# A change to a kernel

A Trainium2 kernel in raw Bass. Each change is traced through the code before it is run; then its result is given, and at the end why.

## The inputs

The reference program's inputs, by name, type and shape:

~~~text
x: float32 [8, 256, 256]
cond_8: float32 [8, 8]
L0_cond_skill_gate: float32 [8, 256, 1024]
L0_cond_skill_up: float32 [8, 256, 1024]
L0_cond_skill_down: float32 [8, 1024, 256]
L0_cond_shared_gate: float32 [256, 1024]
L0_cond_shared_up: float32 [256, 1024]
L0_cond_shared_down: float32 [1024, 256]
L0_attn_in_proj_weight: float32 [768, 256]
L0_attn_in_proj_bias: float32 [768]
L0_attn_out_w: float32 [256, 256]
L0_attn_out_b: float32 [256]
L0_cond2_W_base: float32 [256, 256]
L0_cond2_b_base: float32 [256]
L0_cond2_As: float32 [8, 16, 256]
L0_cond2_Bs: float32 [8, 256, 16]
L0_ffn_Ws1: float32 [256, 1024]
L0_ffn_bs1: float32 [1024]
L0_ffn_Ws2: float32 [512, 256]
L0_ffn_bs2: float32 [256]
L0_ffn_We1: float32 [12, 256, 1536]
L0_ffn_be1: float32 [12, 1536]
L0_ffn_We2: float32 [12, 768, 256]
L0_ffn_be2: float32 [12, 256]
L0_ffn_Wr: float32 [256, 12]
L0_ffn_br: float32 [12]
~~~

## The kernel

This version passes the check below. Parts that the changes do not touch are left out, as marked.

~~~python
from contextlib import ExitStack
import numpy as np
import concourse.bass as bass
from concourse import mybir
F32 = mybir.dt.float32
F32R = mybir.dt.float32r
I32 = mybir.dt.int32
U32 = mybir.dt.uint32
ALU = mybir.AluOpType
ACT = mybir.ActivationFunctionType
AX_X = mybir.AxisListType.X
ds = bass.ds
P = 128
B, S, D = 8, 256, 256
T = B * S
C = D // P
TT = T // P
COND_E, COND_I, COND_K = 8, 1024, 2
PAIR = 2 * P
# ... lines 20 to 22 left out
COND_PAIRS = COND_I // PAIR
# ... lines 24 to 27 left out
SGP = S // SG
GRP = 16
NG = SGP // GRP
SGT = SGP * B
LR = 16
LORA_SCALE = 2.0
E, HS, HR = 12, 512, 768
TAU = 1.5
ES = 256
# ... lines 37 to 39 left out
BLK = 512
NB = T // BLK
C_ID, C_MASK, C_HEADS = 0, P, 2 * P
# ... lines 43 to 52 left out
S_W, S_ROW, S_N = D, D + 1, D + 2
V_BQ, V_BK, V_OB, V_BB, V_BA, V_BG, V_W = 0, 2, 4, 6, 8, 12, 16
R_BV, R_BS2, R_BR, R_W = 0, D, 2 * D, 2 * D + E
W_QKV, W_O, W_B, W_A, W_L, W_W = 0, 1536, 2048, 2560, 2816, 3072
class Chip:
    def __init__(self, ins, out):
        self.xT = ins["xT"]
# ... lines 60 to 71 left out
def stage_cond(nc, k):
    with ExitStack() as ctx:
# ... lines 74 to 77 left out
        def sem(name):
            return ctx.enter_context(nc.semaphore("a_" + name))
        RING = 4
        NQ = 2 * MLPS * COND_PAIRS
        BQ = NQ // 2
        XP = COND_PAIRS * COND_K
# ... lines 84 to 101 left out
        w_hi = sb("w_hi", [P, RING + COND_PAIRS, CHUNK], F32R)
        w_lo = sb("w_lo", [P, RING + COND_PAIRS, CHUNK], F32R)
        x_raw = [sb(f"x_raw{i}", [P, C, S]) for i in range(2)]
        x_hi = [sb(f"x_hi{i}", [P, C, S], F32R) for i in range(2)]
        x_lo = [sb(f"x_lo{i}", [P, C, S], F32R) for i in range(2)]
        g_act = [sb(f"g_act{i}", [P, 2 * S]) for i in range(2)]
        hid = [sb(f"hid{i}", [P, 2 * S]) for i in range(2)]
        h_hi = [sb(f"h_hi{i}", [P, 2 * S], F32R) for i in range(2)]
        h_lo = [sb(f"h_lo{i}", [P, 2 * S], F32R) for i in range(2)]
        ps_g = [ps(f"ps_g{i}", [P, 2 * S]) for i in range(2)]
        ps_u = [ps(f"ps_u{i}", [P, 2 * S]) for i in range(2)]
        ps_d = [ps(f"ps_d{i}", [P, C, S]) for i in range(2)]
# ... lines 114 to 118 left out
        rows_in = sem("rows_in")
        w_bc = sem("w_bc")
        w_col_ok = sem("w_col_ok")
        raw_in = [sem(f"raw_in{i}") for i in range(RING)]
        x_in = [sem(f"x_in{i}") for i in range(2)]
        w_hi_ok = sem("w_hi_ok")
        w_lo_ok = sem("w_lo_ok")
        x_hi_ok = sem("x_hi_ok")
        x_lo_ok = sem("x_lo_ok")
        gu_ok = sem("gu_ok")
        gelu_ok = sem("gelu_ok")
        hid_ok = sem("hid_ok")
        h_hi_ok = sem("h_hi_ok")
        h_lo_ok = sem("h_lo_ok")
        down_ok = sem("down_ok")
        c_ok = sem("c_ok")
        par_in = sem("par_in")
        empty = sem("empty")
        x_out = sem("x_out")
        ident1 = sb("ident1", [1, P])
        U = ES // P
        slots = sb("slots", [P, U, S_N])
        block = ctx.enter_context(nc.Block())
        @block.sync
# ... lines 143 to 158 stand in the diff
                    at = half * XP + n
                    sp.wait_ge(w_lo_ok, it * (6 * XP) + 3 * (at + 1))
                    sp.dma_start(w_raw[n % RING][:, :], k.cond_w[ds(e, 1), n % COND_PAIRS].rearrange("e p n -> (e p) n")
                                 ).then_inc(raw_in[n % RING], 16)
            def next_x(b, half):
                sp.wait_ge(x_lo_ok, b - 1)
                sp.dma_start(x_raw[half][:, :, :], k.xT[:, :, ds(b * S, S)]).then_inc(x_in[half], 16)
            with sp.Fori(0, STEPS - 1) as it:
                for half in range(2):
                    expert = [sp.value_load(i_row[0:1, ds(it * 4 + half * 2 + j, 1)], min_val=0, max_val=COND_E - 1)
                              for j in range(COND_K)]
                    batch(it, half)
                    next_x(it * 2 + half + 2, half)
            for half in range(2):
                b = 2 * (STEPS - 1) + half
                expert = [sp.value_load(i_row[0:1, 2 * b + j:2 * b + j + 1], min_val=0, max_val=COND_E - 1)
                          for j in range(COND_K)]
                batch(STEPS - 1, half)
            sp.wait_ge(par_in, 64)
        @block.gpsimd
        def _(pool):
            pool.wait_ge(route, 12)
            pool.dma_start(w_row[0:1, :].rearrange("o (b m) -> o b m", b=B), wk3[:, :]).then_inc(rows_in, 16)
            pool.dma_start(i_row[0:1, :].rearrange("o (b m) -> o b m", b=B), top_i[:, 0:COND_K]).then_inc(rows_in, 16)
# ... lines 183 to 185 left out
            pool.tensor_copy(slots[:, :, S_ROW:S_N].bitcast(U32), k.head_sb[:, C_PAD:C_HEAD].unsqueeze(2)
                             ).then_inc(empty, 1)
            pool.wait_ge(empty, 2)
            x_v = k.x_slots.rearrange("(t u p) d -> p t u d", u=U, p=P)
# ... lines 190 to 192 left out
            pool.dma_start(k.out[T:T + ES, :].rearrange("(u p) d -> p u d", p=P), slots[:, :, 0:D]).then_inc(x_out, 16)
            pool.wait_ge(x_out, 16 * NT + 16)
        @block.scalar
        def _(act):
# ... lines 197 to 199 left out
            def weight_heads(slot, raw, landed):
                act.wait_ge(raw_in[raw], landed)
                for i in range(3):
                    act.activation(w_hi[:, slot, i * PIECE:(i + 1) * PIECE],
                                   w_raw[raw][:, i * PIECE:(i + 1) * PIECE], ACT.Copy).then_inc(w_hi_ok, 1)
            def x_heads(half, landed):
                act.wait_ge(x_in[half], landed)
                act.activation(x_hi[half][:, :, :], x_raw[half][:, :, :], ACT.Copy).then_inc(x_hi_ok, 1)
            weight_heads(RING, 0, 16)
            x_heads(0, 16)
            for m in range(1, COND_PAIRS):
                weight_heads(RING + m, m, 16)
            def step(it, last):
                for q in range(NQ):
# ... lines 214 to 218 left out
                    act.activation(h_hi[q % 2][:, :], hid[q % 2][:, :], ACT.Copy).then_inc(h_hi_ok, 1)
# ... lines 220 to 230 left out
        def _(dve):
# ... lines 232 to 236 left out
            dve.sem_inc(hid_ok, 2)
            dve.sem_inc(c_ok, 2)
# ... lines 239 to 258 left out
            def x_tails(half, b):
                dve.wait_ge(x_hi_ok, b + 1)
                dve.tensor_tensor(x_lo[half][:, :, :], x_raw[half][:, :, :], x_hi[half][:, :, :].bitcast(F32),
# ... lines 262 to 264 left out
            for m in range(1, COND_PAIRS):
# ... lines 266 to 269 left out
            def step(it, last):
                for q in range(NQ):
                    half, ql = divmod(q, BQ)
                    m = ql // COND_PAIRS
# ... lines 274 to 282 left out
                    if 0 <= n < XP:
                        weight_tails(n % RING, n % RING, it * (6 * XP) + 3 * (COND_PAIRS + half * XP + n))
# ... lines 285 to 295 left out
        def _(pe):
            pe.sem_inc(down_ok, 2)
            def gate_up(it, q):
# ... lines 299 to 301 left out
                if ql >= COND_PAIRS:
                    n = ql - COND_PAIRS
                    slot = n % RING
                    pe.wait_ge(w_lo_ok, it * (6 * XP) + 3 * (COND_PAIRS + half * XP + n + 1))
# ... lines 306 to 309 left out
                for dst, off in ((ps_g[q % 2], 0), (ps_u[q % 2], PIECE)):
                    for i in range(2):
                        for c in range(C):
                            cols = slice(off + c * PAIR + i * P, off + c * PAIR + (i + 1) * P)
                            wh, wl = w_hi[:, slot, cols], w_lo[:, slot, cols]
                            o = dst[:, i * S:(i + 1) * S]
# ... lines 316 to 319 left out
            def down(it, q):
                half, ql = divmod(q, BQ)
                slot = (ql - COND_PAIRS) % RING if ql >= COND_PAIRS else RING + ql
# ... lines 323 to 325 left out
                for d in range(C):
                    for i in range(2):
                        cols = slice(2 * PIECE + i * D + d * P, 2 * PIECE + i * D + (d + 1) * P)
                        wh, wl = w_hi[:, slot, cols], w_lo[:, slot, cols]
                        hh, hl = h_hi[q % 2][:, i * S:(i + 1) * S], h_lo[q % 2][:, i * S:(i + 1) * S]
# ... lines 331 to 337 left out
            pe.wait_ge(rows_in, 32)
# ... lines 339 to 347 left out
def span(start, n):
    return slice(start, start + n) if isinstance(start, int) else ds(start, n)
# ... lines 350 to 353 left out
def stage_attention(nc, k):
    with ExitStack() as ctx:
# ... lines 356 to 359 left out
        def sem(name):
            return ctx.enter_context(nc.semaphore("b_" + name))
        ROWS = 32
        NJ = P // ROWS
        NS = NG * NJ
# ... lines 365 to 374 left out
        x_raw = sb("x_raw", [P, C, B, SGP])
        qq = sb("qq", [P, C, SGT])
        qm = [sb(f"qm{i}", [P, C, 2, P]) for i in range(2)]
# ... lines 378 to 397 left out
        x_in = sem("x_in")
# ... lines 399 to 402 left out
        qm_ok = [sem(f"qm{o}_ok") for o in range(2)]
# ... lines 404 to 429 left out
        def _(sp):
            sp.dma_start(sh_raw[:, :], k.shared_w[0]).then_inc(sh_in, 16)
            sp.dma_start(k.cst[:, :], k.consts).then_inc(cst_in, 16)
            x_v = k.xT.rearrange("p c (b s) -> p c b s", b=B)
            with sp.Fori(0, SG) as it:
                sp.wait_ge(x2_ok, it * 2 + 2)
                for c in range(C):
                    sp.dma_start(x_raw[:, c, :, :], x_v[:, c, :, ds(it * SGP, SGP)]).then_inc(x_in, 16)
# ... lines 438 to 442 left out
        def block_of(it, c):
            return grouped(k.c_sb[:, :, c, span(it * SGP, SGP)])
# ... lines 445 to 455 left out
        def _(pool):
            pool.sem_inc(sm_lo_ok, 2)
            pool.sem_inc(alo_ok, 2)
# ... lines 459 to 475 left out
                                   ).then_inc(alo_ok, 1)
            def step(it, last):
                for n in range(NS):
                    pool.wait_ge(sm_hi_ok, it * NS + n + 1)
                    pool.tensor_tensor(sm_lo[n % 4][:, :, :], sm[n % 2][:, :, :], sm_hi[n % 4][:, :, :].bitcast(F32),
                                       ALU.subtract).then_inc(sm_lo_ok, 1)
                    if n >= 2 * NJ + LAG and (n - LAG) % NJ == 0:
                        attended_tails(it, (n - LAG) // NJ - 2)
                attended_tails(it, NG - 2)
                attended_tails(it, NG - 1)
                if not last:
                    value_tails(it + 1)
            value_tails(0)
            with pool.Fori(0, SG - 1) as it:
                step(it, False)
            step(SG - 1, True)
        @block.scalar
        def _(act):
            def c_heads(it):
                for c in range(C):
                    act.activation(by_group(c_hi[:, c, :]), block_of(it, c), ACT.Copy).then_inc(c_hi_ok, 1)
# ... lines 497 to 509 stand in the diff
                masked(it, 0)
                masked(it, 1)
                for e in range(C):
                    act.wait_ge(pj_ok, it * 8 + e + 3)
                    act.activation(kk[:, e, :], ps_a[e][:, :], ACT.Relu, bias=k.vec_sb[:, V_BK + e:V_BK + e + 1]
                                   ).then_inc(qk_ok, 1)
            def value_heads(it):
                for g in range(NG):
                    act.wait_ge(v_ok, it * NG + g + 1)
                    for o in range(2):
                        ins = act.activation(v_hi[:, g, :, o, o * HD:(o + 1) * HD], v_raw[:, g, :, o, :], ACT.Copy)
                    ins.then_inc(v_hi_ok, 1)
            def numerators(it, g):
                act.wait_ge(pv_ok, it * NS + (g + 1) * NJ + 4)
                act.wait_ge(n_ok, it * NG + g + 1)
                for j in range(NJ):
                    ins = act.activation(num[j * ROWS:(j + 1) * ROWS, :, :],
                                         ps_o[g % 2][0:ROWS, j, :, :], ACT.Copy)
                ins.then_inc(num_ok, 1)
            def attended_heads(it, g):
                act.wait_ge(n_ok, it * NG + g + 2)
                act.activation(at_hi[:, :, g * P:(g + 1) * P], an[g % 2][:, :, :], ACT.Copy).then_inc(ahi_ok, 1)
            def step(it, last):
                for n in range(NS):
                    act.wait_ge(m_ok, it * NS + n + 3)
                    act.wait_ge(pv_ok, it * NS + n + 1)
                    act.activation(sm_hi[n % 4][:, :, :], sm[n % 2][:, :, :], ACT.Copy).then_inc(sm_hi_ok, 1)
                    if n + 2 < NS:
                        act.wait_ge(s_ok, it * NS + n + 2)
                        masked(it, n + 2)
# ... lines 540 to 546 left out
                    if last and n < LATE:
# ... lines 548 to 550 left out
                        act.activation(hi, raw, ACT.Copy).then_inc(late_hi_ok, 1)
# ... lines 552 to 564 left out
            for i in range(WN // BLK):
                cols = slice(i * BLK, (i + 1) * BLK)
                act.activation(w_hi[:, cols], k.attn_raw[:, cols], ACT.Copy).then_inc(w_hi_ok, 1)
            queries_keys(0)
            act.wait_ge(ones_ok, 1)
            value_heads(0)
            with act.Fori(0, SG - 1) as it:
                step(it, False)
            step(SG - 1, True)
        @block.vector
        def _(dve):
            dve.sem_inc(m_ok, 2)
            dve.sem_inc(n_ok, 1)
            dve.sem_inc(den_ok, 2)
            dve.sem_inc(x2_ok, 2)
            dve.sem_inc(qm_ok[1], 1)
            mask = k.head_sb[:, C_MASK:C_MASK + P].unsqueeze(1).broadcast_to([P, 4, P])
            def c_tails(it):
                for c in range(C):
                    dve.wait_ge(c_hi_ok, it * 2 + c + 1)
                    dve.tensor_tensor(by_group(c_lo[:, c, :]), block_of(it, c), by_group(c_hi[:, c, :]).bitcast(F32),
                                      ALU.subtract).then_inc(c_lo_ok, 1)
            def masked(it, n):
                g, j = divmod(n, NJ)
                head = C_HEADS + 2 * j + 1
                dve.tensor_scalar(qm[n % 2][:, :, 1, :], qq[:, :, g * P:(g + 1) * P], k.head_sb[:, head:head + 1],
                                  None, ALU.mult).then_inc(qm_ok[1], 1)
# ... lines 592 to 598 stand in the diff
                    dve.wait_ge(pj_ok, it * 8 + g + 5)
                    dve.tensor_tensor(v_raw[:, g, :, :, :].rearrange("p h o d -> p (h o d)"), ps_a[g % 2][:, 0:D],
                                      k.rows_sb[:, R_BV:R_BV + D], ALU.add).then_inc(v_ok, 1)
            def norm(it, g, part):
                if part == 0:
                    dve.wait_ge(pv_ok, it * NS + (g + 1) * NJ + 4)
                if part < 2:
                    for j in (2 * part, 2 * part + 1):
                        ins = dve.tensor_scalar(den[j * ROWS:(j + 1) * ROWS, :, :], ps_o[g % 2][ROWS:VW, j, :, :],
                                                EPS, None, ALU.max)
                    if part == 1:
                        ins.then_inc(den_ok, 1)
                    return
                if part == 2:
                    dve.wait_ge(den_ok, it * NG + g + 3)
                dve.reciprocal(rec[:, part - 2, :], den[:, part - 2, :]).then_inc(rec_ok, 1)
                if part == 3:
                    dve.wait_ge(rec_ok, it * (2 * NG) + 2 * g + 2)
                    dve.wait_ge(num_ok, it * NG + g + 3)
                    dve.wait_ge(alo_ok, it * NG + g + 1)
                    dve.tensor_tensor(an[g % 2][:, :, :], num[:, :, :], rec[:, :, :], ALU.mult).then_inc(n_ok, 1)
            def step(it, last):
                for n in range(NS):
                    dve.wait_ge(s_ok, it * NS + n + 2)
# ... lines 623 to 629 stand in the diff
                    if not last and n == 3:
                        c_tails(it + 1)
                    if last and n < LATE:
                        dve.wait_ge(late_hi_ok, n + 1)
                        hi, lo, raw = late_piece(n)
                        dve.tensor_tensor(lo, raw, hi.bitcast(F32), ALU.subtract).then_inc(late_lo_ok, 1)
                for m in range(NS - NJ - LAG, NS - 4):
                    norm(it, *divmod(m, 4))
                if not last:
                    first_masked(it + 1)
                for part in range(4):
                    norm(it, NG - 1, part)
                if not last:
                    values(it + 1)
                dve.wait_ge(x_in, it * 32 + 32)
                for e in range(C):
                    dve.wait_ge(o_ok, it * 2 + e + 3)
                    dve.tensor_tensor(grouped(k.x2[:, e, :, span(it * SGP, SGP)]), by_group(o_tmp[e][:, :]),
                                      grouped(x_raw[:, e, :, :]), ALU.add).then_inc(x2_ok, 1)
            dve.memset(frame[:, :, :], 0.0).then_inc(zero_ok, 1)
            dve.wait_ge(zero_ok, 1)
            for o in range(2):
# ... lines 652 to 668 left out
        def _(pe):
            pe.sem_inc(s_ok, 1)
            pe.sem_inc(pv_ok, 4)
            pe.sem_inc(o_ok, 2)
            pe.sem_inc(num_ok, 2)
            def query_key(it, n):
                e, base = n % 2, (n // 2) * D
# ... lines 676 to 678 left out
                else:
                    pe.wait_ge(qk_ok, it * 4 + n - 1)
                for c in range(C):
                    cols = slice(c * 3 * D + base + e * P, c * 3 * D + base + (e + 1) * P)
                    mm = three(pe, ps_a[n % 2][:, :], w_hi[:, cols], w_lo[:, cols], c_hi[:, c, :], c_lo[:, c, :],
                               c == 0, c == C - 1)
                mm.then_inc(pj_ok, 1)
            def value(it, g):
                if g < 2:
                    pe.wait_ge(qk_ok, it * 4 + g + 3)
                else:
                    pe.wait_ge(v_ok, it * NG + g - 1)
                tok = slice(g * P, (g + 1) * P)
                for c in range(C):
                    cols = slice(c * 3 * D + 2 * D, (c + 1) * 3 * D)
                    mm = three(pe, ps_a[g % 2][:, 0:D], c_hi[:, c, tok], c_lo[:, c, tok], w_hi[:, cols], w_lo[:, cols],
                               c == 0, c == C - 1)
                mm.then_inc(pj_ok, 1)
            def scores(it, n):
                g, j = divmod(n, NJ)
                tok = slice(g * P, (g + 1) * P)
# ... lines 700 to 706 stand in the diff
                                   start=True, stop=True)
                mm.then_inc(s_ok, 1)
            def pv(it, n):
                g, j = divmod(n, NJ)
                if j == 0:
                    pe.wait_ge(num_ok, it * NG + g + 1)
                    pe.wait_ge(den_ok, it * NG + g + 1)
                    pe.wait_ge(v_lo_ok, it * NG + g + 1)
                pe.wait_ge(sm_lo_ok, it * NS + n + 3)
                for e in range(C):
                    for o in range(2):
                        s, pair = 2 * e + o, e * (H // 4) + j
                        out = ps_o[g % 2][:, j, e, :]
                        vh, vl = v_hi[:, g, pair, o, :], v_lo[:, g, pair, o, :]
                        pe.matmul(out, vh, sm_hi[n % 4][:, s, :], start=(j % 2 == 0 and s == 0), stop=False,
                                  skip_group_check=True)
                        pe.matmul(out, vh, sm_lo[n % 4][:, s, :], start=False, stop=False, skip_group_check=True)
                        mm = pe.matmul(out, vl, sm_hi[n % 4][:, s, :], start=False, stop=(o == 1),
                                       skip_group_check=True)
                mm.then_inc(pv_ok, 1)
            def output(it, last):
                pe.wait_ge(alo_ok, it * NG + NG + 2)
                for e in range(C):
                    if not last:
                        pe.wait_ge(v_ok, it * NG + NG + NG - 1 + e)
                    for c in range(C):
                        cols = slice(W_O + c * D + e * P, W_O + c * D + (e + 1) * P)
# ... lines 734 to 736 left out
            def step(it, last):
                for n in range(NS):
# ... lines 739 to 744 left out
                pv(it, NS - 3)
                if not last:
                    query_key(it + 1, 1)
                pv(it, NS - 2)
                pv(it, NS - 1)
# ... lines 750 to 767 left out
def stage_lora(nc, k):
    with ExitStack() as ctx:
# ... lines 770 to 773 left out
        def sem(name):
            return ctx.enter_context(nc.semaphore("c_" + name))
        A0, L0 = W_A - W_B, W_L - W_B
        U = BLK // P
# ... lines 778 to 785 left out
        y = sb("y", [P, C, BLK])
        logit = sb("logit", [P, U, E])
        lt = sb("lt", [P, U, E])
        top = sb("top", [P, U, 8])
        top_i = sb("top_i", [P, U, 8], U32)
        idx = sb("idx", [P, U, 2])
        ps_h = ps("ps_h", [P, BLK])
        ps_y = [ps(f"ps_y{i}", [P, BLK]) for i in range(C)]
        ps_l = ps("ps_l", [P, U, E])
        ps_t = [ps(f"ps_t{i}", [P, 2, D]) for i in range(2)]
        par_in = sem("par_in")
        lw_ok = sem("lw_ok")
        x_hi_ok = sem("x_hi_ok")
        x_lo_ok = sem("x_lo_ok")
        h_ok = sem("h_ok")
        ha_ok = sem("ha_ok")
        ha_hi_ok = sem("ha_hi_ok")
        ha_lo_ok = sem("ha_lo_ok")
        ym_ok = sem("ym_ok")
        y_ok = sem("y_ok")
        y_hi_ok = sem("y_hi_ok")
        y_lo_ok = sem("y_lo_ok")
# ... lines 808 to 814 stand in the diff
        def _(sp):
            sp.dma_start(lora_raw[:, :], k.lora_w).then_inc(par_in, 16)
            sp.dma_start(router[:, :, :], k.router).then_inc(par_in, 16)
        def cols_of(it):
            return span(it * BLK, BLK)
        def x2_of(it, c):
            return k.x2[:, c, it * 2:it * 2 + 2, :].rearrange("p b s -> p (b s)")
        @block.gpsimd
        def _(pool):
            pool.sem_inc(y_lo_ok, 2)
            with pool.Fori(0, NB) as it:
                for o in range(C):
                    pool.wait_ge(y_hi_ok, it * 2 + o + 1)
                    cols = ds(it * BLK, BLK)
                    pool.tensor_tensor(k.y_lo[:, o, cols], y[:, o, :], k.y_hi[:, o, cols].bitcast(F32), ALU.subtract
                                       ).then_inc(y_lo_ok, 1)
        @block.scalar
        def _(act):
            def x_heads(it):
                for c in range(C):
                    act.activation(x_hi[:, c, cols_of(it)], x2_of(it, c), ACT.Copy).then_inc(x_hi_ok, 1)
            def hidden_heads(it):
                act.wait_ge(ha_ok, it * 2 + 2)
                act.activation(ha_hi[:, :], ha[:, :], ACT.Copy).then_inc(ha_hi_ok, 1)
            def outputs(it):
                for o in range(C):
                    act.wait_ge(ym_ok, it * 2 + o + 1)
                    act.wait_ge(y_lo_ok, it * 2 + o + 1)
                    act.activation(y[:, o, :], ps_y[o][:, :], ACT.Identity, bias=k.vec_sb[:, V_BB + o:V_BB + o + 1]
                                   ).then_inc(y_ok, 1)
# ... lines 845 to 850 stand in the diff
            x_heads(NB - 1)
# ... lines 852 to 863 stand in the diff
                    dve.tensor_tensor(x_lo[:, c, cols_of(it)], x2_of(it, c), x_hi[:, c, cols_of(it)].bitcast(F32),
                                      ALU.subtract).then_inc(x_lo_ok, 1)
            def hidden(it):
                dve.wait_ge(h_ok, it + 1)
                for b in range(2):
                    cols = slice(b * S, (b + 1) * S)
                    dve.tensor_scalar(ha[:, cols], ps_h[:, cols], lora_w[:, span(it * 2 + b, 1)], None, ALU.mult
                                      ).then_inc(ha_ok, 1)
                dve.wait_ge(ha_hi_ok, it + 1)
                dve.tensor_tensor(ha_lo[:, :], ha[:, :], ha_hi[:, :].bitcast(F32), ALU.subtract).then_inc(ha_lo_ok, 1)
# ... lines 874 to 882 stand in the diff
                dve.tensor_tensor(logit[:, :, :], ps_l[:, :, :],
                                  k.rows_sb[:, R_BR:R_BR + E].unsqueeze(1).broadcast_to([P, U, E]), ALU.add
                                  ).then_inc(route, 1)
                dve.wait_ge(route, it * R + 1)
                dve.tensor_scalar(lt[:, :, :], logit[:, :, :], 1.0 / TAU, None, ALU.mult).then_inc(lg_ok, 1)
                dve.wait_ge(lg_ok, it + 2)
                turned(it)
                for u in range(U):
                    ins = dve.max(top[:, u, :], lt[:, u, :])
                ins.then_inc(route, 1)
                dve.wait_ge(route, it * R + 2)
                dve.tensor_tensor(k.dif[:, tiles], top[:, :, 1], top[:, :, 0], ALU.subtract)
                for u in range(U):
                    ins = dve.max_index(top_i[:, u, :], top[:, u, :], lt[:, u, :])
                ins.then_inc(route, 1)
                dve.wait_ge(route, it * R + 3)
                dve.tensor_copy(idx[:, :, :], top_i[:, :, 0:2]).then_inc(route, 1)
                dve.wait_ge(route, it * R + 4)
                iota = k.cst[:, C_IOTA:C_IOTA + E].unsqueeze(1).broadcast_to([P, U, E])
                for j in range(2):
                    dve.tensor_tensor(k.one_hot[j][:, tiles, :], iota, idx[:, :, j:j + 1].broadcast_to([P, U, E]),
                                      ALU.is_equal)
# ... lines 905 to 912 left out
            with dve.Fori(0, NB - 1) as it:
                hidden(it + 1)
                choices(it)
            choices(NB - 1)
        @block.tensor
        def _(pe):
            def base(it):
# ... lines 920 to 923 left out
                               x_lo[:, c, cols_of(it)], c == 0, c == C - 1)
                mm.then_inc(h_ok, 1)
                for o in range(C):
                    if not (isinstance(it, int) and it == 0):
                        pe.wait_ge(y_ok, it * 2 + o - 1)
                    for c in range(C):
                        cols = slice(c * D + o * P, c * D + (o + 1) * P)
                        three(pe, ps_y[o][:, :], k.lora_hi[:, cols], k.lora_lo[:, cols], x_hi[:, c, cols_of(it)],
                                   x_lo[:, c, cols_of(it)], c == 0, False)
            def lora(it):
                pe.wait_ge(ha_lo_ok, it + 1)
                for o in range(C):
                    cols = slice(L0 + o * P, L0 + (o + 1) * P)
                    three(pe, ps_y[o][:, :], k.lora_hi[:, cols], k.lora_lo[:, cols], ha_hi[:, :], ha_lo[:, :], False,
                          True).then_inc(ym_ok, 1)
            def finish(it):
                pe.wait_ge(y_ok, it * 2 + 2)
                pe.wait_ge(lg_ok, it + 1)
                for u in range(U):
                    for c in range(C):
                        mm = pe.matmul(ps_l[:, u, :], y[:, c, u * P:(u + 1) * P], router[:, c, :],
# ... lines 945 to 951 stand in the diff
                            mm = pe.transpose(ps_t[i][:, u, c * P:(c + 1) * P], y[:, c, tok],
                                              k.head_sb[:, C_ID:C_ID + P])
                    mm.then_inc(t_ok, 1)
            base(0)
            lora(0)
            pe.wait_ge(par_in, 32)
            with pe.Fori(0, NB - 1) as it:
                base(it + 1)
                finish(it)
                lora(it + 1)
            finish(NB - 1)
def stage_route(nc, k):
    with ExitStack() as ctx:
        def sb(name, shape, dt=F32):
            return ctx.enter_context(nc.sbuf_tensor("d_" + name, shape, dt))
        def ps(name, shape, dt=F32):
            return ctx.enter_context(nc.psum_tensor("d_" + name, shape, dt))
        def sem(name):
            return ctx.enter_context(nc.semaphore("d_" + name))
        NI = HS // P
        U = BLK // P
# ... lines 973 to 976 left out
        both = sb("both", [P, TT, E])
# ... lines 978 to 981 left out
        tiles = sb("tiles", [P, E])
# ... lines 983 to 992 left out
        x_raw = sb("x_raw", [P, C, BLK])
        base = [sb(f"base{i}", [P, 2, D]) for i in range(2)]
# ... lines 995 to 1003 left out
        ps_o = [ps(f"ps_o{i}", [P, 2, D]) for i in range(2)]
        ps_r = [ps(f"ps_r{i}", [P, TT, E]) for i in range(2)]
        x_in = sem("x_in")
# ... lines 1007 to 1023 left out
        def _(sp):
            out_v = k.out[0:T, :].rearrange("(t p) d -> p t d", p=P)
            def load(it):
                for c in range(C):
                    sp.dma_start(x_raw[:, c, :], k.x2[:, c, span(it * 2, 2), :].rearrange("p b s -> p (b s)")
                                 ).then_inc(x_in, 16)
            def store(it):
                for i in range(2):
                    sp.wait_ge(base_ok, it * 2 + i + 3)
                    sp.dma_start(out_v[:, span(it * U + 2 * i, 2), :], base[i][:, :, :]).then_inc(base_out[i], 16)
            for i in range(2):
                sp.sem_inc(base_out[i], 16)
            load(0)
            with sp.Fori(0, NB - 1) as it:
# ... lines 1038 to 1040 left out
            store(NB - 1)
            for i in range(2):
                sp.wait_ge(base_out[i], 16 * NB + 16)
        @block.gpsimd
        def _(pool):
            pool.wait_ge(pos_ok, 2)
            for n in range(TT):
                for j in range(2):
                    pool.indirect_dma_start(out=k.x_slots, out_offset=bass.IndirectOffsetOnAxis(ap=pos[j][:, n:n + 1], axis=0),
                                            in_=k.y_nat[j][:, n, :], in_offset=None).then_inc(moved, 16)
            pool.wait_ge(moved, 16 * 2 * TT)
        @block.scalar
        def _(act):
            act.activation(ex[:, :], k.dif[:, :], ACT.Exp).then_inc(exped, 1)
            with act.Fori(0, NB) as it:
                for i in range(NI):
# ... lines 1057 to 1061 left out
                    act.activation(h_hi[i % 2][:, :], hid[i % 2][:, :], ACT.Copy).then_inc(h_hi_ok, 1)
        @block.vector
        def _(dve):
# ... lines 1065 to 1069 left out
            dve.sem_inc(hid_ok, 2)
            dve.sem_inc(base_ok, 2)
# ... lines 1072 to 1076 left out
            for j, gate in enumerate((gate0, gate1)):
                dve.tensor_copy(k.y_nat[j][:, :, S_W:S_ROW], gate[:, :].unsqueeze(2))
                dve.tensor_copy(k.y_nat[j][:, :, S_ROW:S_N].bitcast(U32), cst[:, C_TOK:C_TOK + TT].unsqueeze(2))
# ... lines 1080 to 1086 left out
            then(dve.tensor_reduce(tiles[:, :], more[:, :, :], AX_X, ALU.add))
            then(dve.tensor_tensor_scan(tend[:, :], cst[:, C_ONE:C_ONE + E], tiles[:, :], 0.0, ALU.mult, ALU.add))
            then(dve.tensor_tensor(tbeg[:, :], tend[:, :], tiles[:, :], ALU.subtract))
# ... lines 1090 to 1104 left out
            with dve.Fori(0, NB) as it:
# ... lines 1106 to 1113 left out
                for i in range(2):
                    dve.wait_ge(base_out[i], it * 16 + 16)
                    dve.tensor_tensor(base[i][:, :, :], ps_o[i][:, :, :],
                                      rows[:, R_BS2:R_BS2 + D].unsqueeze(1).broadcast_to([P, 2, D]), ALU.add
                                      ).then_inc(base_ok, 1)
        @block.tensor
        def _(pe):
            pe.sem_inc(down_ok, 2)
            def act_gate(it, i):
                j, t = divmod(i, ITP)
                pe.wait_ge(hid_ok, it * NI + i + 1)
                tok = span((it + i // NI) * BLK, BLK)
                i, j = i % NI, j % (NI // ITP)
                for dst, off in ((ps_a[i % 2], 0), (ps_g[i % 2], PIECE)):
                    for c in range(C):
                        cols = slice(off + c * PAIR + t * P, off + c * PAIR + (t + 1) * P)
                        wh, wl = w_hi[:, j, cols], w_lo[:, j, cols]
                        pe.matmul(dst[:, :], wh, k.y_hi[:, c, tok], start=(c == 0), stop=False)
                        pe.matmul(dst[:, :], wh, k.y_lo[:, c, tok], start=False, stop=False)
                        mm = pe.matmul(dst[:, :], wl, k.y_hi[:, c, tok], start=False, stop=(c == C - 1))
                mm.then_inc(ag_ok, 1)
            def down(it, i):
                j, t = divmod(i, ITP)
                pe.wait_ge(h_lo_ok, it * NI + i + 1)
                cols = slice(2 * PIECE + t * D, 2 * PIECE + (t + 1) * D)
                wh, wl = w_hi[:, j, cols], w_lo[:, j, cols]
                for u in range(U):
                    tok = slice(u * P, (u + 1) * P)
                    hh, hl = h_hi[i % 2][:, tok], h_lo[i % 2][:, tok]
                    o = ps_o[u // 2][:, u % 2, :]
                    last = i == NI - 1
                    pe.matmul(o, hh, wh, start=False, stop=False, skip_group_check=True)
                    pe.matmul(o, hh, wl, start=False, stop=False, skip_group_check=True)
                    mm = pe.matmul(o, hl, wh, start=False, stop=last, skip_group_check=True)
                mm.then_inc(down_ok, 1)
            def residual(it):
                pe.wait_ge(x_in, it * 32 + 32)
                pe.wait_ge(base_ok, it * 2 + 2)
                for u in range(U):
                    for c in range(C):
                        mm = pe.matmul(ps_o[u // 2][:, u % 2, c * P:(c + 1) * P], x_raw[:, c, u * P:(u + 1) * P],
# ... lines 1155 to 1166 stand in the diff
                        act_gate(it, i + 1)
                    if i == 0:
                        residual(it)
                    down(it, i)
            with pe.Fori(0, NB - 1) as it:
                step(it, False)
            step(NB - 1, True)
def stage_experts(nc, k):
    with ExitStack() as ctx:
        def sb(name, shape, dt=F32):
            return ctx.enter_context(nc.sbuf_tensor("e_" + name, shape, dt))
        def ps(name, shape, dt=F32):
            return ctx.enter_context(nc.psum_tensor("e_" + name, shape, dt))
        def sem(name):
            return ctx.enter_context(nc.semaphore("e_" + name))
        NP = FFN_PAIRS
        RING = 2 * NP
        NQ = 2 * NP
        STEPS = NT // 2
        U = ES // P
        assert NT == 2 * STEPS + 1
# ... lines 1188 to 1190 left out
        ident = k.head_sb[:, C_ID:C_ID + P]
        b1 = sb("b1", [P, RING, B1])
        b2 = [sb(f"b2_{i}", [P, D]) for i in range(2)]
        x_raw = [sb(f"x_raw{i}", [P, U, S_N]) for i in range(2)]
        wgt = [sb(f"wgt{i}", [P, U]) for i in range(2)]
        row = [sb(f"row{i}", [P, U], U32) for i in range(2)]
        b2w = [sb(f"b2w{i}", [P, U, D]) for i in range(2)]
# ... lines 1198 to 1203 left out
        yo = [sb(f"yo{i}", [P, U, D]) for i in range(2)]
        ps_a = [ps(f"ps_a{i}", [P, 2, ES]) for i in range(2)]
        ps_g = [ps(f"ps_g{i}", [P, 2, ES]) for i in range(2)]
        ps_o = [ps(f"ps_o{i}", [P, U, D]) for i in range(2)]
        ps_t = ps("ps_t", [P, C, ES])
        raw_in = [sem(f"raw_in{i}") for i in range(RING)]
        b_in = [sem(f"b_in{i}") for i in range(2)]
        x_in = [sem(f"x_in{i}") for i in range(2)]
# ... lines 1212 to 1214 left out
        t_ok = sem("t_ok")
# ... lines 1216 to 1230 left out
        x_v = k.x_slots.rearrange("(t u p) d -> p t u d", u=U, p=P)
# ... lines 1232 to 1239 left out
        def is_last(it, q, tiles=1):
            return isinstance(it, int) and it == STEPS - 1 and q >= NP + NQ - tiles * NP
# ... lines 1242 to 1244 left out
        def _(sp):
            def tile(it, half):
                t = it * 2 + half
                tt = span(t, 1)
                e = sp.value_load(k.tile_e[0:1, tt], min_val=0, max_val=E - 1)
                sp.wait_ge(meta_ok, t + 1)
                sp.dma_start(x_raw[half][:, :, :], x_v[:, tt, :, :].rearrange("p o u d -> p (o u) d")
                             ).then_inc(x_in[half], 16)
# ... lines 1253 to 1262 left out
        def _(pool):
            pool.sem_inc(wd_lo_ok, RING)
            pool.sem_inc(meta_ok, 2)
            pool.sem_inc(yo_free, 2)
            def bias(it, half):
                e = pool.value_load(k.tile_e[0:1, span(it * 2 + half, 1)], min_val=0, max_val=E - 1)
                pool.dma_start(b2[half % 2][:, :], k.be2[ds(e, 1), :].broadcast_to([P, D])
                               ).then_inc(b_in[half % 2], 16)
            def may_take(it, half):
                pool.wait_ge(x_in[half % 2], it * 16 + 16 * (1 + half // 2))
                pool.wait_ge(t_ok, it * 2 + half + 3)
            def take(it, half):
                b = half % 2
                pool.tensor_copy(wgt[b][:, :].unsqueeze(2), x_raw[b][:, :, S_W:S_ROW])
                pool.tensor_copy(row[b][:, :].unsqueeze(2), x_raw[b][:, :, S_ROW:S_N].bitcast(U32)
# ... lines 1278 to 1282 left out
            def weighted_bias(it, half):
                b = half % 2
                for u in range(U):
# ... lines 1286 to 1289 left out
            def add(it, half):
                b = half % 2
                for u in range(U):
# ... lines 1293 to 1301 left out
            def pair(it, q):
# ... lines 1303 to 1321 left out
                if j == 2 and not is_first(it, q):
                    pool.sem_inc(yo_free, 1)
# ... lines 1324 to 1335 left out
        def _(act):
            def weight_heads(slot, landed, pieces=range(3)):
                act.wait_ge(raw_in[slot], landed)
                for i in pieces:
                    cols = slice(i * PIECE, (i + 1) * PIECE)
                    act.activation(w_hi[:, slot, cols], w_raw[slot][:, cols], ACT.Copy).then_inc(w_hi_ok, 1)
            def x_heads(it, half):
                act.wait_ge(t_ok, it * 2 + half + 3)
                act.activation(x_hi[half % 2][:, :, :], ps_t[:, :, :], ACT.Copy).then_inc(x_hi_ok, 1)
            def pair(it, q):
# ... lines 1346 to 1355 left out
                for i in range(2):
                    act.wait_ge(hid_ok, it * (2 * NQ) + 2 * q + i + 5)
                    act.activation(h_hi[q % 2][:, i, :], hid[q % 2][:, i, :], ACT.Copy).then_inc(h_hi_ok, 1)
# ... lines 1359 to 1367 left out
        def _(dve):
            dve.sem_inc(x_lo_ok, 1)
            dve.sem_inc(hid_ok, 4)
            dve.sem_inc(yo_ok, 2)
# ... lines 1372 to 1378 left out
            def x_tails(it, half):
                dve.wait_ge(x_hi_ok, it * 2 + half + 1)
                dve.tensor_tensor(x_lo[half % 2][:, :, :], ps_t[:, :, :], x_hi[half % 2][:, :, :].bitcast(F32),
                                  ALU.subtract).then_inc(x_lo_ok, 1)
            def copy_out(it, half):
# ... lines 1384 to 1387 left out
                for u in range(U):
# ... lines 1389 to 1414 left out
        def _(pe):
            pe.sem_inc(t_ok, 2)
            pe.sem_inc(down_ok, 2)
            def turn(it, half):
                pe.wait_ge(x_in[half % 2], it * 16 + 16 * (1 + half // 2))
                pe.wait_ge(x_lo_ok, it * 2 + half + 1)
                for u in range(U):
                    for c in range(C):
                        mm = pe.transpose(ps_t[:, c, u * P:(u + 1) * P], x_raw[half % 2][:, u, c * P:(c + 1) * P], ident)
                mm.then_inc(t_ok, 1)
# ... lines 1425 to 1438 left out
            def down(it, q):
# ... lines 1440 to 1444 left out
                for i in range(2):
                    pe.wait_ge(h_lo_ok, it * (2 * NQ) + 2 * q + i + 1)
                    cols = slice(2 * PIECE + i * D, 2 * PIECE + (i + 1) * D)
                    wh, wl = w_hi[:, slot, cols], w_lo[:, slot, cols]
                    for u in range(U):
# ... lines 1450 to 1465 left out
def program(nc, ins, out):
# ... lines 1467 to 1470 left out
    with ExitStack() as ctx:
# ... lines 1472 to 1474 left out
        k.head_sb = sb("head_sb", [P, C_HEAD])
        with ExitStack() as inner:
# ... lines 1477 to 1481 left out
            k.c_sb = sb("c_sb", [P, B, C, S])
            stage_cond(nc, k)
            k.cst = sb("cst", [P, C_W])
            k.x2 = sb("x2", [P, C, B, S])
# ... lines 1486 to 1490 left out
            k.y_nat = [sb(f"y_nat{j}", [P, TT, S_N]) for j in range(2)]
# ... lines 1492 to 1516 left out
def packed(**i):
# ... lines 1518 to 1526 left out
    cond = [mlp(g[e], u[e], d[e], COND_PAIRS) for e in range(COND_E)]
    cond.append(mlp(f["L0_cond_shared_gate"], f["L0_cond_shared_up"], f["L0_cond_shared_down"], COND_PAIRS))
# ... lines 1529 to 1531 left out
    bs = f["L0_cond2_Bs"].transpose(0, 2, 1).reshape(P, D)
    ffn = np.stack([mlp(w1[e][:, :HR], w1[e][:, HR:], w2[e], FFN_PAIRS) for e in range(E)])
    rows = np.concatenate([qkv_b[2 * D:], f["L0_ffn_bs2"], f["L0_ffn_br"]])
    arrays = {
        "xT": halves(f["x"].reshape(T, D).T),
# ... lines 1537 to 1541 left out
        "attn_w": cat(halves(f["L0_attn_in_proj_weight"].T), halves(f["L0_attn_out_w"].T),
                      halves(f["L0_cond2_W_base"].T), halves(f["L0_cond2_As"].reshape(P, D).T), bs),
        "vec": cat(col(qkv_b[:D]), col(qkv_b[D:2 * D]), col(f["L0_attn_out_b"]), col(f["L0_cond2_b_base"]),
# ... lines 1545 to 1552 left out
def kernel(**inputs):
# ... lines 1554 to 1557 left out
    ins = {n: nc.dram_tensor("in_" + n, a.shape, F32, kind="ExternalInput").ap() for n, a in arrays.items()}
    out = nc.dram_tensor("out", (T + ES, D), F32, kind="ExternalOutput").ap()
    program(nc, ins, out)
    r = _run(nc, [{"in_" + n: a for n, a in arrays.items()}], core_ids=[0])
    return r.results[0]["out"][:T].reshape(B, S, D)
~~~

## The check

Each version is built for the chip and then run in the instruction-level simulator with its race detector on. The run must end, and the outputs must be finite and agree with the reference within bounds. A version can fail by a data race, a semaphore race, a deadlock, NaN or inf, wrong values, a read of memory that it has not written, or a refusal by the build. The simulator fills memory that was never written with NaN and refuses most reads of bytes that still belong to an earlier tile.

## Change 1, to the kernel above

~~~diff
--- before.py
+++ after.py
@@ -143,16 +143,21 @@
         def _(sp):
             sp.dma_start(cond[:, :], k.cond_8).then_inc(cond_in, 16)
             sp.dma_start(ident1[:, :], k.consts[0:1, C_ONE:C_ONE + P]).then_inc(ones_in, 16)
-            for m in range(COND_PAIRS):
-                if m == 1:
-                    for b in range(2):
-                        sp.dma_start(x_raw[b][:, :, :], k.xT[:, :, b * S:(b + 1) * S]).then_inc(x_in[b], 16)
+            def shared(m):
                 sp.dma_start(w_raw[m][:, :], k.cond_w[COND_E, m]).then_inc(raw_in[m], 16)
+            def first_x(b):
+                sp.dma_start(x_raw[b][:, :, :], k.xT[:, :, b * S:(b + 1) * S]).then_inc(x_in[b], 16)
+            shared(0)
+            first_x(0)
+            shared(1)
+            sp.wait_ge(rows_in, 32)
+            shared(2)
+            shared(3)
+            first_x(1)
             sp.dma_start(k.attn_raw[:, :], k.attn_w).then_inc(par_in, 16)
             sp.dma_start(k.vec_sb[:, :], k.vec).then_inc(par_in, 16)
             sp.dma_start(k.rows_sb[:, :], k.rows).then_inc(par_in, 16)
             sp.dma_start(k.head_sb[:, :], k.consts[:, 0:C_HEAD]).then_inc(par_in, 16)
-            sp.wait_ge(rows_in, 32)
             def batch(it, half):
                 for n in range(XP):
                     e = expert[n // COND_PAIRS]
@@ -497,13 +502,15 @@
             def masked(it, n):
                 g, j = divmod(n, NJ)
                 head = C_HEADS + 2 * j
-                act.activation(qm[n % 2][:, :, 0, :], qq[:, :, g * P:(g + 1) * P], ACT.Copy,
-                               scale=k.head_sb[:, head:head + 1]).then_inc(qm_ok[0], 1)
+                for o in range(2 - n % 2):
+                    ins = act.activation(qm[n % 2][:, :, o, :], qq[:, :, g * P:(g + 1) * P], ACT.Copy,
+                                         scale=k.head_sb[:, head + o:head + o + 1])
+                ins.then_inc(qm_ok[0], 1)
             def queries_keys(it):
                 for e in range(C):
                     act.wait_ge(pj_ok, it * 8 + e + 1)
                     act.wait_ge(s_ok, it * NS + 1)
-                    act.wait_ge(qm_ok[1], it * NS + 1)
+                    act.wait_ge(qm_ok[1], it * (NS // 2) + 1)
                     act.activation(qq[:, e, :], ps_a[e][:, :], ACT.Relu, bias=k.vec_sb[:, V_BQ + e:V_BQ + e + 1]
                                    ).then_inc(qk_ok, 1)
                 act.wait_ge(qk_ok, it * 4 + 2)
@@ -592,7 +599,6 @@
             def first_masked(it):
                 dve.wait_ge(qk_ok, it * 4 + 2)
                 dve.wait_ge(s_ok, it * NS + 1)
-                masked(it, 0)
                 masked(it, 1)
             def values(it):
                 for g in range(NG):
@@ -623,7 +629,7 @@
                     dve.wait_ge(sm_lo_ok, it * NS + n + 1)
                     dve.tensor_tensor(sm[n % 2][:, :, :], ps_s[n % 2][:, :].rearrange("p (h t) -> p h t", h=4), mask,
                                       ALU.mult).then_inc(m_ok, 1)
-                    if n + 2 < NS:
+                    if n + 2 < NS and n % 2 == 1:
                         masked(it, n + 2)
                     if n >= NJ + LAG:
                         norm(it, *divmod(n - NJ - LAG, 4))
@@ -700,7 +706,7 @@
                 if n == 0:
                     pe.wait_ge(qk_ok, it * 4 + 4)
                 pe.wait_ge(qm_ok[0], it * NS + n + 1)
-                pe.wait_ge(qm_ok[1], it * NS + n + 2)
+                pe.wait_ge(qm_ok[1], it * (NS // 2) + (n + 1) // 2 + 1)
                 pe.wait_ge(m_ok, it * NS + n + 1)
                 for e in range(C):
                     mm = pe.matmul(ps_s[n % 2][:, e * 2 * P:(e + 1) * 2 * P], kk[:, e, tok], qm[n % 2][:, e, :, :],
@@ -808,7 +814,7 @@
         lm_ok = sem("lm_ok")
         lg_ok = sem("lg_ok")
         t_ok = sem("t_ok")
-        yn_ok = sem("yn_ok")
+        yn_ok = [sem(f"yn{j}_ok") for j in range(2)]
         route = sem("route")
         block = ctx.enter_context(nc.Block())
         @block.sync
@@ -845,6 +851,12 @@
                 for o in range(C):
                     act.wait_ge(y_ok, it * 2 + o + 1)
                     act.activation(k.y_hi[:, o, span(it * BLK, BLK)], y[:, o, :], ACT.Copy).then_inc(y_hi_ok, 1)
+            def turned(it):
+                for i in range(2):
+                    act.wait_ge(t_ok, it * 2 + i + 1)
+                    act.activation(k.y_nat[1][:, span(it * U + 2 * i, 2), 0:D], ps_t[i][:, :, :], ACT.Copy
+                                   ).then_inc(yn_ok[1], 1)
+            act.sem_inc(yn_ok[1], 2)
             for n in range(NB - 1):
                 x_heads(n)
             hidden_heads(0)
@@ -852,12 +864,14 @@
             with act.Fori(0, NB - 1) as it:
                 outputs(it)
                 hidden_heads(it + 1)
+                turned(it)
             outputs(NB - 1)
+            turned(NB - 1)
         @block.vector
         def _(dve):
             R = 4
             dve.sem_inc(lg_ok, 1)
-            dve.sem_inc(yn_ok, 2)
+            dve.sem_inc(yn_ok[0], 2)
             def x_tails(it):
                 for c in range(C):
                     dve.wait_ge(x_hi_ok, it * 2 + c + 1)
@@ -874,9 +888,7 @@
             def turned(it):
                 for i in range(2):
                     dve.wait_ge(t_ok, it * 2 + i + 1)
-                    for j in range(2):
-                        ins = dve.tensor_copy(k.y_nat[j][:, span(it * U + 2 * i, 2), 0:D], ps_t[i][:, :, :])
-                    ins.then_inc(yn_ok, 1)
+                    dve.tensor_copy(k.y_nat[0][:, span(it * U + 2 * i, 2), 0:D], ps_t[i][:, :, :]).then_inc(yn_ok[0], 1)
             def choices(it):
                 tiles = span(it * U, U)
                 dve.wait_ge(lm_ok, it + 1)
@@ -945,7 +957,8 @@
                                        start=(c == 0), stop=(c == C - 1))
                 mm.then_inc(lm_ok, 1)
                 for i in range(2):
-                    pe.wait_ge(yn_ok, it * 2 + i + 1)
+                    for j in range(2):
+                        pe.wait_ge(yn_ok[j], it * 2 + i + 1)
                     for u in range(2):
                         for c in range(C):
                             tok = slice((2 * i + u) * P, (2 * i + u + 1) * P)
@@ -1155,12 +1168,12 @@
                                        cst[:, C_ID:C_ID + P], start=(u % 2 == 0 and c == 0), stop=False,
                                        skip_group_check=True)
                 mm.then_inc(res_ok, 1)
-            act_gate(0, 0)
             pe.wait_ge(both_ok, 1)
             flat = both[:, :, :].rearrange("p t e -> p (t e)")
             pe.matmul(ps_r[0][:, :, :].rearrange("p t e -> p (t e)"), cst[:, C_TRI:C_TRI + P], flat, start=True, stop=True)
             pe.matmul(ps_r[1][:, :, :].rearrange("p t e -> p (t e)"), cst[:, C_ONE:C_ONE + P], flat, start=True, stop=True
                       ).then_inc(ranks, 1)
+            act_gate(0, 0)
             def step(it, last):
                 for i in range(NI):
                     if not (last and i == NI - 1):
~~~

### Trace

1. Hunks in order.
- stage_cond SP: reorders the first loads; `sp.wait_ge(rows_in, 32)` moves ahead of `shared(2)`, `shared(3)`, `first_x(1)` and the four `par_in` DMAs. Touches `raw_in`, `x_in`, `rows_in`, `w_raw`, `x_raw`.
- Attention ACT `masked`: also writes `qm[0][:, :, 1, :]` for even n; the `qm_ok[1]` wait is rescaled.
- DVE `first_masked`: drops `masked(it, 0)`.
- DVE `step`: `masked` only for odd n.
- PE `scores`: new `qm_ok[1]` count.
- stage_lora: `yn_ok` becomes two semaphores.
- ACT gains `turned`, copying `ps_t[i]` into `y_nat[1]`, and seeds `yn_ok[1]`.
- ACT loop calls `turned`; DVE seeds `yn_ok[0]`.
- DVE `turned` copies only into `y_nat[0]`.
- PE `finish` waits on both `yn_ok[j]`.
- stage_route PE: `act_gate(0, 0)` moves behind the rank matmuls.

2. stage_cond loads. COND_PAIRS = 1024/256 = 4, so `shared(0..3)` covers the old loop, each adding 16 to `raw_in[m]`. Both `x_in` still receive 16.
Does the earlier wait on `rows_in` close a cycle? `rows_in` is raised by the pool after `pool.wait_ge(route, 12)`. The producers of `route` (DVE 239 to 258) are left out. The printed code has `cond` and `ident1` loaded before the wait.
ACT runs `weight_heads(RING + m, m, 16)` for m = 2, 3 in its prologue, and these now need `rows_in`. A cycle would need `route` to depend on ACT work placed after those calls, or on `par_in`. Any ACT share of routing before them would stand in lines 197 to 199, left out. The printed lines show no cycle; the point cannot be settled from them.

3. Attention counts. `it * 8 + g + 5` with four query/key projections gives NG = 4. NJ = 128/32 = 4, so NS = 16.
DVE increments of `qm_ok[1]` per trip: `masked(it, 1)` plus n + 2 = 3, 5, ..., 15, which is 8 = NS//2. The seed is 1.
After DVE's mask for odd n the value is 8·it + 1 + (n+1)/2.
- PE at n = 1 waits 8·it + 2, reached by mask 1.
- At n = 7 it waits 8·it + 5, reached by mask 7.
- At n = 15 it waits 8·it + 9, the last mask.
- At n = 0 it waits 8·it + 1, already met; at n = 2 it waits 8·it + 2.
For even n both halves come from ACT and `qm_ok[0]` still rises once per n, so `it * NS + n + 1` holds.

4. Is the first ACT write for even n covered, when only the second carries `then_inc`? The passing code uses the same shape in `value_heads`, but the ground is the order on the queue. The Trainium skill, PSUM — Partial Sum Buffer, states that ScalarE's queue is strict FIFO and that an engine-attached increment fires at completion. The two writes go to disjoint slices, o = 0 and o = 1.
The scale column `head + 1` is the one DVE read before, C_HEADS + 2j + 1, loaded in stage_cond under `par_in`. A `[128,1]` SBUF scale is legal for ScalarE.

5. Overwrite of `qm[0][:, :, 1, :]` by ACT against PE's earlier read. In `step`, `act.wait_ge(s_ok, it * NS + n + 2)` means scores n has finished, with seed 1, before mask n + 2 is written. In `queries_keys`, `s_ok >= it * NS + 1` covers all scores of the previous trip.
Overwrite of `qq` against DVE's reads: `qm_ok[1] >= 8·it + 1` is all eight masks of trip it − 1. Both hazards close on those waits.

6. stage_lora `t_ok`. PE `finish(it)` raises `t_ok` to 2·it + i + 1 after transposing into `ps_t[i]`. The tile is `[P, 2, D]` fp32, 2·256·4 = 2048 bytes per partition, one whole bank on all four quadrants.
Refill: PE waits `yn_ok[j] >= 2·it + i + 1`. With seed 2, it = 0 passes at once; it = 1, i = 0 needs 3, the copy of (0, 0) on each engine; it = 3, i = 1 needs 8, the copy of (2, 1). The write side is closed.

7. Deadlock from ACT's `turned`? In trip it ACT runs `outputs(it)`, `hidden_heads(it + 1)`, `turned(it)`. PE runs `base(it + 1)`, `finish(it)`, `lora(it + 1)`.
`hidden_heads(it + 1)` needs DVE's `hidden(it + 1)`, which needs `h_ok` from `base(it + 1)`. `finish(it)` needs `y_ok` from `outputs(it)`, `lg_ok` and the copies of trip it − 1, all issued earlier. `lora(it + 1)` needs `ha_lo_ok`, which follows `hidden_heads(it + 1)`, ahead of `turned(it)`. Every wait points backwards, so the run can proceed.

8. Are the two readers of `ps_t[i]` kept apart?
- ACT: `act.wait_ge(t_ok, it * 2 + i + 1)`, then an activation reading `ps_t[i][:, :, :]`.
- DVE: `dve.wait_ge(t_ok, it * 2 + i + 1)`, then `tensor_copy` reading `ps_t[i][:, :, :]`.
Both are released by one increment. For it = 0, ACT arrives at `turned(0)` after `hidden_heads(1)`. DVE arrives after its `ha_hi_ok` wait, `ha_lo`, and the logit steps of `choices(0)`.
The last ACT increment DVE waits on is `ha_hi_ok`, which precedes ACT's `turned(0)`. ACT's last wait on DVE is `ha_ok`, which precedes DVE's `turned(0)`. Neither engine waits on the other's `yn_ok`.
The same holds for it = 1, 2 and for `turned(NB - 1)` with it = 3. All eight pairs of reads are unordered.
The Trainium skill, PSUM — Partial Sum Buffer, states that any two engines on one bank and quadrant at once raise `PSUM_COLLISION`, a ScalarE read against a VectorE read included, with wrong data to the readers. Before the change both copies were on DVE alone. This is a PSUM bank conflict with no ordering edge on any schedule.

9. `y_nat[1][..., 0:D]` is fully written by ACT over tiles 0 to 15 and is read only in the next stage. The stage boundary code is not printed.

10. stage_route. PE now waits `both_ok >= 1` before `act_gate(0, 0)`. Before, it waited after, and `both_ok` could not have needed more than that one gate. A cycle would need DVE's `both` to follow a wait on `ag_ok`; its producer lies in the prologue (1072 to 1104, partly left out), ahead of the loop that consumes gates. `ps_r` and `ps_a`/`ps_g` are separate tensors. Nothing printed blocks here.

11. Weighing. The attention counts agree at the first, middle and last n, and the lora waits form no cycle. The moved `rows_in` wait could hang in stage_cond, which would come first, but no printed line shows that. The unordered ACT and DVE reads of the `ps_t[i]` banks follow from printed lines and are present on every trip. The run is expected to stop in stage_lora at `turned(0)` with a PSUM bank conflict.

Verdict before the run: it fails with a data race (chance of passing: 17 in 100).

### Result

The version failed with a data race.

~~~text
PsumBankConflict: PSUM bank conflict (core 0): DVE READ(c_ps_t0) and the earlier Activation READ(c_ps_t0) both use PSUM bank 4, partitions 0-31, and nothing orders them: the earlier instruction is Activation instruction #736 and engine DVE is only synchronized with Activation instructions through #735.
Prior Instruction I-5620 : ACT Activation out=[dt.float32@y_nat1_set:R[Activation_tmp_5618][[4128, 128], [258, 2], [1, 256]]] in=[dt.float32@c_ps_t0_set:[[512, 128], [1, 512]], 0, 1, 0] func=ActivationFunctionType.Copy  update:S[c_yn1_ok]++1
Current Instruction I-5715 : DVE TensorCopy out=[dt.float32@y_nat0_set:R[DVE_tmp_5720][[4128, 128], [258, 2], [1, 256]]] in=[dt.float32@c_ps_t0_set:[[512, 128], [1, 512]]]  update:S[c_yn0_ok]++1
~~~

## Trying a fix

Step 8 found this. The message's `c_ps_t0` is `ps_t[0]`: ACT's copy, instruction #736, feeds `y_nat[1]`; DVE's feeds `y_nat[0]` and is synchronized only through #735. ACT's copy must wait for DVE's, at `yn_ok[0]` count it * 2 + i + 3.

~~~diff
--- before.py
+++ after.py
@@ -855,4 +855,5 @@
                 for i in range(2):
                     act.wait_ge(t_ok, it * 2 + i + 1)
+                    act.wait_ge(yn_ok[0], it * 2 + i + 3)
                     act.activation(k.y_nat[1][:, span(it * U + 2 * i, 2), 0:D], ps_t[i][:, :, :], ACT.Copy
                                    ).then_inc(yn_ok[1], 1)
~~~

With seed 2, DVE's copy (it, i) raises `yn_ok[0]` to it * 2 + i + 3, so ACT reads each bank after DVE; the last wait, 10, equals the total. DVE's `turned(it)` needs only `hidden_heads(it + 1)` and `outputs(it)`, both ahead of ACT's `turned(it)`, so no cycle appears. PE's refill still waits for both copies. The remaining risk is a hidden fault in left-out lines or in stage_route. Chance of passing: 88 in 100.

The patched version passed the check.

The run confirms that the new wait orders the two reads of each `ps_t[i]`, without a deadlock; the patched version was not run on a chip. The patch cures the fault, giving up the overlap of the two copies of one bank. The forecast's "needs only" is false: DVE's `turned(it)` also needs ACT's `turned(it - 1)`, through `pe.wait_ge(yn_ok[j], it * 2 + i + 1)`. That too lies ahead, so no cycle follows. The try's "must wait" is too strong: either order keeps the reads apart, and DVE's copy could instead wait on `yn_ok[1]` (not run).

## Why change 1 failed

The deciding rule comes from the Trainium skill, PSUM — Partial Sum Buffer: two engines on one bank and quadrant at once collide, read against read included. Before the change both copies ran on DVE, so no second engine read the bank.

A chip would be harmed whenever the two reads overlap: `PSUM_COLLISION`, status 1004, and mostly wrong data for the readers, which near the edge of the overlap can come without the error (not run).

The trace in hindsight. Step 8 decided it, and step 6 supplied the 2048-byte bank. Steps 2, 9 and 10 rested on left-out lines, and NG = 4 in step 3 was inferred from `it * 8`. Step 2 drew the conditions for a cycle too narrowly: `route` depending on the held loads of `shared(2)`, `shared(3)` or `first_x(1)` themselves, through any engine, would close one too. The failing run reached stage_lora, so the doubt of step 2 about a hang on `rows_in` is settled for the simulator. That run never reached the stage_route reorder of step 10; the patched version ran through it and passed, though no run tested that hunk alone. The message does not give the trip, so `turned(0)` is likely.

To carry over. When a PSUM evacuation is split between ScalarE and VectorE, check that waits, direct or through a third engine, put one engine's access after the other's completion for each bank and quadrant they both access; a shared wait on the producer's semaphore does not keep two reads apart.
